# A change to a kernel

A Trainium2 kernel in raw Bass. Each change is traced through the code before it is run; then its result is given, and at the end why.

## The inputs

From the reference program:

~~~python
kernel_name = 'mk_perceiver_d2_seqx_r4_37ab73'
~~~

The reference program's inputs, by name, type and shape:

~~~text
x: float32 [16, 64, 256]
ctx_1024: float32 [16, 1024, 256]
mask_1x1xSxS2_bk0: bool [1, 1, 64, 1024]
L0_xattn_Wq: float32 [256, 256]
L0_xattn_bq: float32 [256]
L0_xattn_Wk: float32 [256, 256]
L0_xattn_bk: float32 [256]
L0_xattn_Wv: float32 [256, 256]
L0_xattn_bv: float32 [256]
L0_xattn_Wo: float32 [256, 256]
L0_xattn_bo: float32 [256]
L0_attn_Wq: float32 [1024, 256]
L0_attn_Wk: float32 [1024, 256]
L0_attn_Wv: float32 [1024, 256]
L0_attn_Wo: float32 [256, 1024]
L0_attn_q_gamma: float32 [64]
L0_attn_q_beta: float32 [64]
L0_attn_k_gamma: float32 [64]
L0_attn_k_beta: float32 [64]
L0_ffn_weights: float32 [256, 256]
L0_ffn_scale: float32 [256]
L0_ffn_bias: float32 [256]
L1_xattn_Wq: float32 [256, 256]
L1_xattn_bq: float32 [256]
L1_xattn_Wk: float32 [256, 256]
L1_xattn_bk: float32 [256]
L1_xattn_Wv: float32 [256, 256]
L1_xattn_bv: float32 [256]
L1_xattn_Wo: float32 [256, 256]
L1_xattn_bo: float32 [256]
L1_attn_ln1_g: float32 [256]
L1_attn_ln1_b: float32 [256]
L1_attn_ln2_g: float32 [256]
L1_attn_ln2_b: float32 [256]
L1_attn_rms_in_w: float32 [256]
L1_attn_Wq: float32 [256, 256]
L1_attn_Wk: float32 [256, 256]
L1_attn_Wv: float32 [256, 512]
L1_attn_conv_q_w: float32 [256, 4]
L1_attn_conv_k_w: float32 [256, 4]
L1_attn_conv_v_w: float32 [512, 4]
L1_attn_Wa: float32 [256, 4]
L1_attn_dt_bias: float32 [4]
L1_attn_A_log: float32 [4]
L1_attn_Wb: float32 [256, 4]
L1_attn_Wg: float32 [256, 512]
L1_attn_o_norm_w: float32 [128]
L1_attn_Wo: float32 [512, 256]
L1_attn_W2: float32 [256, 256]
L1_attn_b2: float32 [256]
L1_ffn_W1: float32 [8, 256, 1024]
L1_ffn_b1: float32 [8, 1024]
L1_ffn_W2: float32 [8, 1024, 256]
L1_ffn_b2: float32 [8, 256]
L1_ffn_Wr: float32 [256, 8]
L1_ffn_br: float32 [8]
~~~

## The kernel

This version passes the check below. Parts that the changes do not touch are left out, as marked.

~~~python
import concourse.bass as bass
from concourse import mybir
from contextlib import ExitStack, contextmanager
import numpy as np
F32 = mybir.dt.float32
BF16 = mybir.dt.bfloat16
U8 = mybir.dt.uint8
U32 = mybir.dt.uint32
ALU = mybir.AluOpType
ACT = mybir.ActivationFunctionType
AXX = mybir.AxisListType.X
P = 128
B, S, D = 16, 64, 256
SK = 1024
N = B * S
NT = N // P
# ... lines 17 to 35 left out
WX = D + 4
X_GATE, X_ROW, X_RS, X_NMR = D, D + 1, D + 2, D + 3
# ... lines 38 to 105 left out
def xt_scalar(act, s, banks, xt, scale=None, bias=None):
    for g in range(2):
        for k in range(KC):
            act.wait_ge(s.tp, 4 * (2 * g + k + 1))
            kw = {} if scale is None else dict(scale=scale[:, k:k + 1], bias=bias[:, k:k + 1])
            act.activation(xt[:, k, g * 512:(g + 1) * 512], banks[2 * g + k][:, :],
                           ACT.Copy if scale is None else ACT.Identity, **kw).then_inc(s.xt, 1)
def stage_abc(nc, c):
    with stage_semaphores(nc) as ctx:
# ... lines 115 to 219 left out
        W = sems("d_", "zero cleared loads fill out")
# ... lines 221 to 276 left out
        def _(pool):
# ... lines 278 to 296 left out
            with pool.Fori(0, steps_) as i:
                at = start_of(pool, i // B)
                pool.wait_ge(L["wfree"], i + 1)
                pool.nop(nofuse=True)
# ... lines 301 to 335 left out
        def exps(act, j, p, out_sem):
            for k in range(KC):
                i = act.activation(pr[:, p, j, k, :], s_bank[j][:, k * KW:(k + 1) * KW], ACT.Exp,
                                   bias=nms[:, p, j, k:k + 1], accum_out=rsum[:, p, 2 * j + k:2 * j + k + 1])
            i.then_inc(out_sem, 1)
        def keys_out(act, p, out_sem):
            for k in range(KC):
                i = act.activation(ks[:, p, k, :], k_bank[:, k * KW:(k + 1) * KW], ACT.Identity, bias=c.col("a_bk", k))
# ... lines 344 to 347 left out
        def _(act):
# ... lines 349 to 351 left out
            def rstd(N_, var, lv, rs, n):
                act.wait_ge(N_["mv"], n)
                act.activation(lv, var, ACT.Ln, bias=eps[:, 0:1]).then_inc(N_["lnv"], 1)
            def rstd2(N_, lv, rs, n):
                act.wait_ge(N_["lnv"], n)
                act.activation(rs, lv, ACT.Exp, scale=-0.5).then_inc(N_["rs"], 1)
# ... lines 358 to 367 left out
            with act.Fori(0, count_of(act)) as i:
                act.wait_ge(L["k"], i + 1)
                act.nop(nofuse=True)
                keys_out(act, 0, L["kev"])
                act.wait_ge(L["v"], i + 1)
                act.nop(nofuse=True)
                values_out(act, 0, L["vev"])
                for j in range(4):
                    act.wait_ge(L["nm"], 4 * i + (j + 1))
                    act.nop(nofuse=True)
# ... lines 378 to 406 left out
            def roots(g, ready, mid, done, t):
                act.wait_ge(ready, t + 1)
                act.activation(lss[:, g, :], ss[:, g, :], ACT.Ln, scale=1.0 / DA, bias=eps[:, 0:1]).then_inc(mid, 1)
                act.wait_ge(mid, t + 1)
                act.activation(rss[:, g, :], lss[:, g, :], ACT.Exp, scale=-0.5).then_inc(done, 1)
            def turned(dst, banks, ready, done, gname, bname, t):
                act.wait_ge(ready, t + 1)
                for i in range(2):
                    a = act.activation(dst[:, 4 * i:4 * i + 4, :].rearrange("p a n -> p (a n)"), banks[i][:, :],
                                       ACT.Identity, scale=c.col(gname, 0), bias=c.col(bname, 0))
                a.then_inc(done, 1)
            def fill_out(i):
                act.wait_ge(W["fill"], i + 1)
                src = q_banks[i % 2][:, :]
                if i < 4:
                    act.activation(c.dk[:, i // 2, (i % 2) * 512:(i % 2 + 1) * 512], src, ACT.Identity,
                                   bias=c.col("d_bk", i // 2)).then_inc(W["out"], 1)
# ... lines 424 to 480 left out
        def _(dve):
# ... lines 482 to 562 left out
            with dve.Fori(0, count_of(dve)) as i:
                b, u = i % B, i // B
                dve.wait_ge(L["nmkept"], i + 1)
                dve.nop(nofuse=True)
                for j in range(4):
                    dve.wait_ge(Lsc[j], i + 1)
                    dve.nop(nofuse=True)
# ... lines 570 to 579 left out
                for g in range(3):
                    dve.wait_ge(L["tp"], 3 * i + (g + 1))
                    dve.nop(nofuse=True)
# ... lines 583 to 589 left out
                dve.nop(nofuse=True)
# ... lines 591 to 598 left out
            dve.nop(nofuse=True)
# ... lines 600 to 683 left out
            for t in range(NT + 1):
# ... lines 685 to 703 left out
                if 0 < t <= NT:
                    xs = c.x[:, t - 1, :]
                    dve.wait_ge(U["oproj"], t)
                    dve.tensor_tensor(xs, xs, k_banks[0][:, 0:D], ALU.add).then_inc(U["xout"], 1)
# ... lines 708 to 726 left out
        def _(pe):
# ... lines 728 to 813 left out
            with pe.Fori(0, count_of(pe)) as i:
                pe.wait_ge(L["ct"], 16 * i + 16)
                pe.nop(nofuse=True)
# ... lines 817 to 823 left out
                pe.nop(nofuse=True)
# ... lines 825 to 827 left out
                pe.nop(nofuse=True)
                scores(lambda j, k: qw[32 * j:32 * j + 32, k, :], 0, Lsc)
                for g in range(3):
# ... lines 831 to 833 left out
                    pe.nop(nofuse=True)
# ... lines 835 to 839 left out
                pe.nop(nofuse=True)
# ... lines 841 to 880 left out
            for b in range(1, B):
# ... lines 882 to 916 left out
                if b == 1:
                    pe.wait_ge(L["folded"], steps_ + 1)
                    pe.nop(nofuse=True)
# ... lines 920 to 1080 left out
def stage_d(nc, c):
    with stage_semaphores(nc) as ctx:
# ... lines 1083 to 1157 left out
        def _(act):
# ... lines 1159 to 1161 left out
            def queries_out(t):
                act.wait_ge(z["qproj"], t + 1)
                for k in range(KC):
                    for e in range(2):
                        a = act.activation(qbd[:, t % 2, k, :, e * S:(e + 1) * S],
                                           m_bank[:, 256 + k * P:256 + (k + 1) * P].rearrange("p (b s) -> p b s", s=S),
                                           ACT.Identity, scale=sc4[:, e:e + 1], bias=bq4[:, k, e:e + 1])
# ... lines 1169 to 1179 left out
            def root(n, t):
                act.wait_ge(z["cmv"], n)
                act.activation(lc[:, n - 1:n], w.mv[:, t, 1:2], ACT.Ln, bias=eps[:, 0:1]).then_inc(z["clv"], 1)
                act.wait_ge(z["clv"], n)
                act.activation(w.rs[:, t:t + 1], lc[:, n - 1:n], ACT.Exp, scale=-0.5).then_inc(z["crs"], 1)
# ... lines 1185 to 1192 left out
            for t in range(NT + 3):
# ... lines 1194 to 1207 left out
                if 1 < t < NT + 2:
                    u = t - 2
                    act.wait_ge(z["mv"], u + 1)
                    act.activation(lv[:, u % 2, 0:1], w.mv[:, u, 1:2], ACT.Ln, bias=eps[:, 0:1])
                    act.activation(lv[:, u % 2, 1:2], w.mv[:, u, 1:2], ACT.Ln, scale=1.0 + 1e-5, bias=eps[:, 1:2]
# ... lines 1213 to 1216 left out
                    act.activation(rs[:, u % 2, :], lv[:, u % 2, :], ACT.Exp, scale=-0.5).then_inc(z["rs"], 1)
# ... lines 1218 to 1222 left out
                if 0 < t <= NT:
# ... lines 1224 to 1228 left out
                    for k in range(KC):
                        a = act.activation(ot[:, u % 2, k, :].rearrange("p (b s) -> p b s", s=S), o2[:, :, k * S:(k + 1) * S],
                                           ACT.Identity, bias=c.col("d_bv", k))
                    a.then_inc(z["ot"], 1)
                if 1 < t < NT + 2:
# ... lines 1234 to 1237 left out
                    act.activation(lms[:, u % 2:u % 2 + 1], ms[:, u % 2:u % 2 + 1], ACT.Ln, scale=1.0 / D, bias=eps[:, 2:3]
                                   ).then_inc(z["lms"], 1)
                    act.wait_ge(z["lms"], u + 1)
                    act.activation(rms[:, u % 2:u % 2 + 1], lms[:, u % 2:u % 2 + 1], ACT.Exp, scale=-0.5).then_inc(z["rms"], 1)
        @block.vector
        def _(dve):
# ... lines 1244 to 1278 left out
            for t in range(NT + 3):
# ... lines 1280 to 1297 left out
                if 1 < t < NT + 2:
                    u = t - 2
                    xs = c.x[:, u, :]
                    dve.wait_ge(z["xbo"], u + 1)
                    dve.wait_ge(z["oproj"], u + 1)
                    dve.tensor_tensor(xs, xs, xp_bank[:, 256:512], ALU.add).then_inc(z["xout"], 1)
                    dve.wait_ge(z["xout"], u + 1)
                    dve.bn_stats(w.st[:, u, :], xs).then_inc(z["stats"], 1)
# ... lines 1306 to 1308 left out
                    dve.scalar_tensor_tensor(h0[:, u % 2, :], xs, w.mv[:, u, 0:1], c.row("e_g1"), ALU.subtract, ALU.mult
# ... lines 1310 to 1454 left out
def stage_e(nc, c):
    with stage_semaphores(nc) as ctx:
# ... lines 1457 to 1506 left out
        z = sems("eps proj tap part conv qkv gproj gate gw ab u eb ea re nabs ex den rden zz z2 po lp sp g dec sq ss ssq lrow lrt lsum lss graw rss irk bk rq2 "
                 "irep lc dabc kk kq scan lT aT lm bdz abd y yout zx x xt0 xt xbd vt bv dl de o osq oss oss2 osd orr ors on "
                 "og ogt ogs enc x1 xs st mv ve sd rs xn xtp xtd f2 b2 gel xout w2b cw w2g fst fmv fve flv frs ftp fxt flg lgs nmr ids ew")
# ... lines 1510 to 1534 left out
        def _(pool):
# ... lines 1536 to 1603 left out
            for i, t in enumerate(VT):
                pool.wait_ge(z["x1"], i + 1)
                pool.tensor_tensor(c.x[:, t, :], c.x[:, t, :], x1[:, t, :], ALU.add).then_inc(z["xs"], 1)
        @block.scalar
        def _(act):
# ... lines 1609 to 1611 left out
            act.activation(eb[:, :, :], ab[:, :, 4:8], ACT.Exp, scale=-1.0).then_inc(z["eb"], 1)
# ... lines 1613 to 1615 left out
            def tap(i):
# ... lines 1617 to 1621 left out
                act.activation(cv[:, i % 3, :, :].rearrange("p b s -> p (b s)"), ps[:, at:at + 1024], ACT.Copy,
                               scale=c.col("e_cw", 4 * m + 3)).then_inc(z["tap"], 1)
# ... lines 1624 to 1634 left out
            def inverse_lengths(g, src):
                act.activation(lss[:, g, :, :].rearrange("p t (c n) -> p t c n", c=2), src, ACT.Ln, scale=1.0 if g else 64.0, bias=eps[:, 1 - g:2 - g]).then_inc(z["lss"], 1)
                act.wait_ge(z["lss"], 2 - g)
                act.activation(rss[:, g, :, :], lss[:, g, :, :], ACT.Exp, scale=-1.0 if g else -0.5).then_inc(z["rss"], 1)
# ... lines 1639 to 1667 left out
            act.activation(dec[:, :, :], sp[:, :, :], ACT.Exp, scale=-1.0).then_inc(z["dec"], 1)
            act.activation(irk[:, :, :], lss[:, 1, :, :], ACT.Exp, scale=0.5).then_inc(z["irk"], 1)
# ... lines 1670 to 1717 left out
            def o_root(g):
                act.wait_ge(z["oss2"], g + 1)
                act.activation(osd[:, of_half(g)], oss[:, of_half(g)], ACT.Sqrt, scale=1.0 / VD, bias=eps[:, 0:1]
# ... lines 1721 to 1771 left out
            act.activation(xb[:, :, X_RS:X_RS + 1].rearrange("p t n -> p (t n)"), w.sd[:, :], ACT.Exp, scale=-0.5).then_inc(z["frs"], 1)
        @block.vector
        def _(dve):
# ... lines 1775 to 1913 left out
            def x_out(i):
                t = VT[i]
                dve.wait_ge(z["gel"], i + 1)
                dve.wait_ge(z["xs"], i + 1)
# ... lines 1918 to 1956 left out
            rs = xb[:, :, X_RS:X_RS + 1]
            dve.scalar_tensor_tensor(xb[:, :, X_NMR:X_NMR + 1].rearrange("p t n -> p (t n)"), w.mv[:, :, 0], -1.0,
# ... lines 1959 to 1963 left out
        def _(pe):
# ... lines 1965 to 2061 left out
            with pe.Fori(1, LEVELS - 1) as lv:
                pe.wait_ge(z["lm"], lv + 1)
                for g in range(4):
                    pe.wait_ge(z["x"], 4 * lv + g - 3)
                    pe.nop(nofuse=True)
                    product(Y[g], lm, x_, g).then_inc(z["y"], 1)
                for g in range(4):
                    pe.wait_ge(z["yout"], 4 * lv + g - 3)
                    pe.wait_ge(z["xt"], 4 * lv + g - 3)
                    pe.nop(nofuse=True)
# ... lines 2072 to 2170 left out
def stage_f(nc, c, out):
    with stage_semaphores(nc) as ctx:
# ... lines 2173 to 2184 left out
        wr, before, ones, tab, ids = c.f_small
# ... lines 2186 to 2188 left out
        place = tab[:, E + 2 * E * NT:].rearrange("p (s n) -> p s n", s=2)
        lb, sh, ex, cand, hot = (sb(n, [P, NT, E]) for n in "lb sh ex cand hot".split())
        posm, posh = (sb(n, [P, E, NT]) for n in "posm posh".split())
        mx, se, ix = (sb(n, [P, NT]) for n in "mx se ix".split())
        run = sb("run", [P, E * NT])
        cmp_ = sb("cmp", [P, E, NT])
        cnt = sb("cnt", [P, E])
        first = sb("first", [P, E + 1])
        pos = sb("pos", [P, NT])
        posi = sb("posi", [P, NT], U32)
        pick = sb("pick", [P, 2, NT, P])
        ends = sb("ends", [1, E], mybir.dt.int32)
        xs = sb("xs", [P, 4, WX])
        xsn = sb("xsn", [P, D])
        row = sb("row", [P, 1], U32)
        xts = sb("xts", [P, 2, KC, P])
        hb = sb("hb", [P, FC, P])
        yb = sb("yb", [P, D])
        hy = sb("hy", [P, D])
        z = sems("lb mx sh ex se rse cand ix hot tot rank run cmp cnt zero first posa posb posh pos posi pick xn picked ends scattered "
                 "xs0 xs nrm row rows_out xst xts hid act ypr yb2 yb stored")
        s_w = [sem(f"w{e}") for e in range(E)]
        block = ctx.enter_context(nc.Block())
        of_tile = lambda i: xs[:, bass.ds(i % 4, 1), :].rearrange("p b n -> p (b n)")
        def tiles(eng, body):
            eng.wait_ge(z["ends"], 1)
            at = 0
            for e in range(E):
                end = eng.value_load(ends[0:1, e:e + 1], min_val=e + 1, max_val=MAXT)
                with eng.Fori(at, end) as i:
                    body(e, i)
                at = end
            return at
        @block.sync
        def _(sp):
            sp.wait_ge(z["scattered"], 16 * NT)
            sp.dma_start(xs[:, 0:2, :], slots[0:2 * P, :].rearrange("(b p) d -> p b d", p=P)).then_inc(z["xs0"], 16)
            sp.dma_start(xs[:, 2, :], slots[2 * P:3 * P, :]).then_inc(z["xs"], 16)
            sp.wait_ge(z["xs"], 16)
            for e in range(3, E):
                if e > 4:
                    sp.wait_ge(s_w[e - 2], 32)
                sp.dma_start(w1[e], c.d["f_w1"][e, :, :].rearrange("(k p) n -> p k n", p=P)).then_inc(s_w[e], 16)
                sp.dma_start(w2[e], c.d["f_w2"][e, :, :].rearrange("(k p) n -> p k n", p=P)).then_inc(s_w[e], 16)
        @block.gpsimd
        def _(pool):
            pool.sem_inc(z["row"], 1)
            pool.dma_start(b2[:, :], c.d["f_b2"].partition_broadcast(P)).then_inc(z["stored"], 16)
            pool.wait_ge(z["rse"], 1)
            pool.wait_ge(z["posi"], 1)
            for t in range(NT):
                pool.indirect_dma_start(slots, bass.IndirectOffsetOnAxis(ap=posi[:, t:t + 1], axis=0),
                                        xb[:, t, :], None).then_inc(z["scattered"], 16)
            pool.wait_ge(z["xs0"], 16)
            def write(e, i):
                pool.wait_ge(z["nrm"], i + 1)
                pool.nop(nofuse=True)
                pool.wait_ge(z["stored"], i * 16 + 16)
                pool.nop(nofuse=True)
                pool.sem_inc(z["rows_out"], 1)
                pool.tensor_copy(row[:, :], of_tile(i)[:, X_ROW:X_ROW + 1].bitcast(U32)).then_inc(z["row"], 1)
                pool.wait_ge(z["row"], i + 2)
                pool.wait_ge(z["yb"], i + 2)
                pool.nop(nofuse=True)
                pool.indirect_dma_start(out, bass.IndirectOffsetOnAxis(ap=row[:, 0:1], axis=0), yb[:, :], None,
                                        bounds_check=N - 1, oob_is_err=False).then_inc(z["stored"], 16)
            end = tiles(pool, write)
            pool.wait_ge(z["stored"], end * 16 + 16)
            pool.nop(nofuse=True)
        @block.scalar
        def _(act):
            def normed(t0, t1):
                for t in range(t0, t1):
                    act.activation(xn[:, t, :], xb[:, t, 0:D], ACT.Identity, scale=xb[:, t, X_RS:X_RS + 1],
                                   bias=xb[:, t, X_NMR:X_NMR + 1]).then_inc(z["xn"], 1)
            normed(0, 2)
            act.wait_ge(z["sh"], 1)
            act.activation(ex[:, :, :], sh[:, :, :], ACT.Exp).then_inc(z["ex"], 1)
            normed(2, NT)
            act.preload_act_table_set("gelu_and_others")
# ... lines 2269 to 2280 stand in the diff
                act.dma_start(of_tile(i + 3), slots[bass.ds(i * P + 3 * P, P), :]).then_inc(z["xs"], 16)
            def hidden(e, i):
                for m in range(FC):
                    act.wait_ge(z["hid"], i * FC + (m + 1))
                    act.activation(hb[:, m, :], bank[m % 4][:, 0:P], ACT.Gelu, bias=c.col("f_b1", e * FC + m)
                                   ).then_inc(z["act"], 1)
                next_rows(i)
            end = tiles(act, hidden)
            act.wait_ge(z["xs"], end * 16 + 16)
            act.nop(nofuse=True)
        @block.vector
        def _(dve):
            dve.tensor_tensor(lb[:, :, :], lg[:, :, :], c.row("f_br").unsqueeze(1).to_broadcast([P, NT, E]), ALU.add
                              ).then_inc(z["lb"], 1)
            dve.memset(first[:, 0:1], 0.0).then_inc(z["zero"], 1)
            dve.wait_ge(z["lb"], 1)
            dve.reduce_max(mx[:, :], lb[:, :, :], AXX).then_inc(z["mx"], 1)
            dve.wait_ge(z["mx"], 1)
            dve.tensor_tensor(sh[:, :, :], lb[:, :, :], mx[:, :].unsqueeze(2).to_broadcast([P, NT, E]), ALU.subtract
                              ).then_inc(z["sh"], 1)
            dve.wait_ge(z["sh"], 1)
            dve.scalar_tensor_tensor(cand[:, :, :], sh[:, :, :], 0.0, iota.unsqueeze(1).to_broadcast([P, NT, E]),
                                     ALU.is_ge, ALU.mult).then_inc(z["cand"], 1)
            dve.wait_ge(z["cand"], 1)
            dve.tensor_reduce(ix[:, :], cand[:, :, :], AXX, ALU.min).then_inc(z["ix"], 1)
            dve.wait_ge(z["ix"], 1)
            dve.tensor_tensor(hot[:, :, :], cand[:, :, :], ix[:, :].unsqueeze(2).to_broadcast([P, NT, E]),
                              ALU.is_equal).then_inc(z["hot"], 1)
            dve.wait_ge(z["ex"], 1)
            dve.reduce_sum(se[:, :], ex[:, :, :], AXX).then_inc(z["se"], 1)
            dve.wait_ge(z["se"], 1)
            dve.reciprocal(xb[:, :, X_GATE:X_GATE + 1].rearrange("p t n -> p (t n)"), se[:, :]).then_inc(z["rse"], 1)
            dve.wait_ge(z["tot"], 1)
            dve.tensor_tensor_scan(run[:, :], again, bank[7][:, 0:E * NT], 0.0, ALU.mult, ALU.add).then_inc(z["run"], 1)
            dve.wait_ge(z["run"], 1)
            by_expert = run[:, :].rearrange("p (e t) -> p e t", e=E)
            dve.tensor_tensor(cmp_[:, :, :], by_expert[:, :, NT - 1:NT].to_broadcast([P, E, NT]), over,
                              ALU.is_gt).then_inc(z["cmp"], 1)
            dve.wait_ge(z["rank"], 1)
            dve.tensor_tensor(posm[:, :, :], by_expert, bank[5][:, 0:E * NT].rearrange("p (e t) -> p e t", e=E),
                              ALU.add).then_inc(z["posa"], 1)
            dve.wait_ge(z["cmp"], 1)
            dve.reduce_sum(cnt[:, :], cmp_[:, :, :], AXX).then_inc(z["cnt"], 1)
            dve.wait_ge(z["cnt"], 1)
            dve.wait_ge(z["zero"], 1)
            dve.tensor_tensor_scan(first[:, 1:E + 1], ones[:, 0:E], cnt[:, :], 0.0, ALU.mult, ALU.add).then_inc(z["first"], 1)
            dve.wait_ge(z["first"], 1)
            dve.wait_ge(z["posa"], 1)
            dve.scalar_tensor_tensor(posm[:, :, :], first[:, 0:E].unsqueeze(2).to_broadcast([P, E, NT]), float(P),
                                     posm[:, :, :], ALU.mult, ALU.add).then_inc(z["posb"], 1)
            dve.wait_ge(z["posb"], 1)
            dve.tensor_tensor(posh[:, :, :], posm[:, :, :], hot[:, :, :].rearrange("p t e -> p e t"), ALU.mult).then_inc(z["posh"], 1)
            dve.wait_ge(z["posh"], 1)
            dve.reduce_sum(pos[:, :], posh[:, :, :].rearrange("p e t -> p t e"), AXX).then_inc(z["pos"], 1)
            dve.wait_ge(z["pos"], 1)
            dve.tensor_copy(posi[:, :], pos[:, :]).then_inc(z["posi"], 1)
            for s in range(2):
                for g in range(2):
                    half = slice(4 * g, 4 * g + 4)
                    dve.tensor_tensor(pick[:, s, half, :], place[:, s:s + 1, :].to_broadcast([P, 4, P]),
                                      pos[:, half].unsqueeze(2).to_broadcast([P, 4, P]), ALU.is_equal).then_inc(z["pick"], 1)
            dve.tensor_copy(ends[:, :], first[0:1, 1:E + 1]).then_inc(z["ends"], 1)
            for k in range(KC):
                dve.wait_ge(z["picked"], 1)
                m = dve.tensor_copy(xts[:, 0, k, :], bank[4 + 2 * k][:, 0:P])
            m.then_inc(z["xts"], 1)
            dve.wait_ge(z["picked"], 2)
            dve.tensor_copy(xsn[:, :], bank[7][:, 0:D]).then_inc(z["nrm"], 1)
            dve.sem_inc(z["yb"], 1)
            dve.sem_inc(z["yb2"], 1)
            dve.wait_ge(z["stored"], 16)
            def out_(e, i):
                dve.wait_ge(z["xst"], i + 2)
                dve.tensor_scalar(xts[:, bass.ds((i + 1) % 2, 1), :, :].rearrange("p b k n -> p (b k n)"), bank[4][:, 0:D],
                                  1.0, None, ALU.mult).then_inc(z["xts"], 1)
                dve.wait_ge(z["ypr"], i + 1)
                dve.wait_ge(z["yb"], i + 1)
                dve.tensor_tensor(hy[:, :], bank[5][:, 0:D], b2[:, e * D:(e + 1) * D], ALU.add).then_inc(z["yb2"], 1)
                dve.wait_ge(z["yb2"], i + 2)
                dve.wait_ge(z["rows_out"], i + 1)
                dve.nop(nofuse=True)
# ... lines 2362 to 2367 stand in the diff
            warm(pe, c, bank[0][:, 0:P], 14)
            pe.wait_ge(z["hot"], 1)
            by_expert = hot[:, :, :].rearrange("p t e -> p e t")
            pe.matmul(bank[7][:, 0:E * NT].rearrange("p (e t) -> p e t", e=E), ones[:, :], by_expert, start=True, stop=True
                      ).then_inc(z["tot"], 1)
            pe.matmul(bank[5][:, 0:E * NT].rearrange("p (e t) -> p e t", e=E), before[:, :], by_expert, start=True, stop=True
                      ).then_inc(z["rank"], 1)
            warm(pe, c, bank[0][:, 0:P], 22)
            for g in range(2):
                pe.wait_ge(z["pick"], g + 1)
                pe.wait_ge(z["xn"], 4 * g + 4)
                for t in range(4 * g, 4 * g + 4):
                    for k in range(KC):
                        m = pe.matmul(bank[4 + 2 * k][:, 0:P], xn[:, t, k * P:(k + 1) * P], pick[:, 0, t, :], start=(t == 0),
                                      stop=(t == NT - 1))
            m.then_inc(z["picked"], 1)
            for t in range(NT):
                if t % 4 == 0:
                    pe.wait_ge(z["pick"], 3 + t // 4)
                m = pe.matmul(bank[7][:, 0:D], pick[:, 1, t, :], xn[:, t, :], start=(t == 0), stop=(t == NT - 1))
            m.then_inc(z["picked"], 1)
            def turn():
                for k in range(KC):
                    m = pe.transpose(bank[4][:, k * P:(k + 1) * P], xsn[:, k * P:(k + 1) * P], c.ident[:, :])
                m.then_inc(z["xst"], 1)
            def tile(e, i):
                pe.wait_ge(z["xts"], i + 1)
                for m in range(FC):
                    pe.wait_ge(z["act"], i * FC + (m + 1))
                    for kk in range(KC):
                        j = pe.matmul(bank[m % 4][:, 0:P], w1[e][:, kk, m * P:(m + 1) * P],
                                      xts[:, bass.ds(i % 2, 1), kk, :].rearrange("p b n -> p (b n)"),
                                      start=(kk == 0), stop=(kk == KC - 1))
                    j.then_inc(z["hid"], 1)
                pe.wait_ge(z["yb2"], i + 1)
                for m in range(FC):
                    if m == 4:
                        pe.wait_ge(z["nrm"], i + 1)
                        turn()
                    pe.wait_ge(z["act"], i * FC + (m + 5))
                    j = pe.matmul(bank[5][:, 0:D], hb[:, m, :], w2[e][:, m, :], start=(m == 0), stop=(m == FC - 1))
                j.then_inc(z["ypr"], 1)
            def body(e, i):
                if e > 2:
                    pe.wait_ge(s_w[e], 32)
                tile(e, i)
            tiles(pe, body)
def build(nc, d, out):
    ctx = ExitStack()
    with ctx:
        c = Names()
        c.d = d
        c.slots = nc.dram_tensor("slots", ((MAXT + 3) * P, WX), F32, kind="Internal").ap()
        def sb(name, shape, dt=F32):
            return ctx.enter_context(nc.sbuf_tensor(name, shape, dt))
        c.xb = sb("x", [P, NT, WX])
        c.x = c.xb[:, :, 0:D]
        c.xn = sb("xnorm", [P, NT, D])
        c.ident = sb("ident", [P, P])
        c.identb = sb("identb", [P, P], BF16)
        c.eo = sb("evenodd", [P, 2])
        c.cols = sb("cols", [P, NCOLS])
        c.rows = sb("rows", [P, NROWS])
        c.w = Names()
        c.w.st = sb("ln_st", [P, NT, 6])
        c.w.mv = sb("ln_mv", [P, NT, 2])
        c.w.ve = sb("ln_ve", [P, NT])
        c.w.sd = sb("ln_sd", [P, NT])
        c.w.rs = sb("ln_rs", [P, NT])
        c.col = lambda n, i: c.cols[:, COLS[n][0] + i:COLS[n][0] + i + 1]
        c.row = lambda n, i=0, m=None: c.rows[:, ROWS[n][0] + i:ROWS[n][0] + i + (m or ROWS[n][1])]
        c.f_small = [ctx.enter_context(nc.sbuf_tensor(f"f_{n}", shape, dt)) for n, shape, dt in (
            ("wr", [P, KC, E], F32), ("before", [P, P], F32), ("ones", [P, P], F32), ("tab", [P, NTAB_F], F32),
            ("ids", [P, NT], U32))]
        c.lg = sb("logits", [P, NT, E])
        with ExitStack() as held_d:
            def sb_d(name, shape, dt=F32):
                return held_d.enter_context(nc.sbuf_tensor(name, shape, dt))
            c.dk = sb_d("d_k", [P, KC, N])
            c.dv = sb_d("d_v", [P, NT, 2, D])
# ... lines 2448 to 2543 left out
~~~

## The check

Each version is built for the chip and then run in the instruction-level simulator with its race detector on. The run must end, and the outputs must be finite and agree with the reference within bounds. A version can fail by a data race, a semaphore race, a deadlock, NaN or inf, wrong values, a read of memory that it has not written, or a refusal by the build. The simulator fills memory that was never written with NaN and refuses most reads of bytes that still belong to an earlier tile.

## Change 1, to the kernel above

~~~diff
--- before.py
+++ after.py
@@ -2269,12 +2269,7 @@
             act.sem_inc(z["act"], 4)
             act.sem_inc(z["xst"], 1)
             def next_rows(i):
-                act.wait_ge(z["xs"], i * 16 + 16)
-                act.wait_ge(z["xst"], i + 2)
-                act.nop(nofuse=True)
-                a = of_tile(i + 2)
-                act.activation(xsn[:, :], a[:, 0:D], ACT.Identity, scale=a[:, X_RS:X_RS + 1], bias=a[:, X_NMR:X_NMR + 1]
-                               ).then_inc(z["nrm"], 1)
+                act.wait_ge(z["scattered"], 16 * NT)
                 act.wait_ge(z["yb"], i + 1)
                 act.wait_ge(z["row"], i + 1)
                 act.nop(nofuse=True)
@@ -2362,6 +2357,11 @@
                 kept = of_tile(i)
                 dve.scalar_tensor_tensor(yb[:, :], hy[:, :], kept[:, X_GATE:X_GATE + 1], kept[:, 0:D], ALU.mult, ALU.add
                                          ).then_inc(z["yb"], 1)
+                dve.wait_ge(z["xs"], i * 16 + 16)
+                dve.nop(nofuse=True)
+                a = of_tile(i + 2)
+                dve.tensor_scalar(xsn[:, :], a[:, 0:D], a[:, X_RS:X_RS + 1], a[:, X_NMR:X_NMR + 1], ALU.mult, ALU.add
+                                  ).then_inc(z["nrm"], 1)
             tiles(dve, out_)
         @block.tensor
         def _(pe):
~~~

### Trace

1. The diff, hunk by hunk.
 - Hunk 1, ACT `next_rows(i)`: removes the waits on `xs` (16i+16) and `xst` (i+2), and the activation that wrote `xsn` from `of_tile(i + 2)` and incremented `nrm`. Adds a wait on `scattered` at 16·NT. Keeps the waits on `yb` and `row` and the DMA into `of_tile(i + 3)` that increments `xs` by 16.
 - Hunk 2, DVE `out_(e, i)`: after the `yb` write, adds a wait on `xs` at 16i+16, a nop, and a `tensor_scalar` into `xsn` from `of_tile(i + 2)` that increments `nrm`.

2. Is `xsn` still protected from being overwritten early? PE `turn()` of tile i reads it after `nrm` i+1 and raises `xst` to i+2, counting ACT's initial `sem_inc`. DVE opens `out_` with `dve.wait_ge(z["xst"], i + 2)`, well before the new write. For i=0 the transpose of tile 1 is complete at `xst`=2, and only then does tile 2 enter `xsn`. The opening wait closes this.

3. Are the `nrm` counts right? The DVE copy from `bank[7]` gives 1, and `out_(0)` gives 2. PE tile 1 waits for 2 and Pool `write(1)` waits for 2. At a middle trip i=3, `out_(3)` gives 5 and PE tile 4 waits for 5. The counts agree, with one producer engine.

4. Operands of the new instruction: `xsn`, `a[:, 0:D]` and two [P,1] scalars are all fp32 in SBUF, both scalars of one dtype. The result is x·rs + nmr, the same formula as the removed Identity activation. `a` uses the dynamic slice already used for `kept`. Legal.

5. Does DVE's new wait close a cycle? For i=0 it needs `xs` 16, which SP's load of tile 2 supplies. For i=1 it needs 32, from ACT's DMA 0, which needs `yb` 1 and `row` 1, both initial increments. For i=3 it needs 64, from DMA 2, which needs `yb` 3 (`out_(1)`) and `row` 3 (`write(1)`, which needs `nrm` 2 from `out_(0)`). All of these lie earlier, including on the last trip. No cycle.

6. Is the slot that DMA i overwrites free? `of_tile(i + 3)` is slot (i−1)%4. `kept` of tile i−1 was read before `yb` reached i+1. Pool's row copy finished at `row` i+1. The new `xsn` read of tile i−1 ran in `out_(i-3)`, earlier on DVE; `out_(i-2)` could not pass its `xst` wait until PE had that result through `nrm`. Free. The DRAM read of `slots` is ordered after the scatters by the added `scattered` wait, which replaces the path lost through SP's `xs` load.

7. What did the removed `act.wait_ge(z["xs"], i * 16 + 16)` order besides the activation? It proved that the previous load on `xs` had landed before ACT issued the next one.
 - At i=0, SP has issued `xs[:, 2, :]` on `xs`. ACT now issues DMA 0 into `xs[:, 3, :]` on the same semaphore after `scattered`, `yb` ≥ 1, `row` ≥ 1 and the hidden-phase waits.
 - `yb` 1 is DVE's `sem_inc`, and `row` 1 is Pool's `sem_inc` at its start. `hid` comes from PE, which depends on `xts` 1, the weights and `act`.
 - Does any of these imply that SP's load finished? PE waits for `s_w[e]` only when e > 2, so the first tiles of experts 0 to 2 carry no such link. Pool's `xs0` wait concerns a different load. None does.

8. Consequence at i=0: two DMAs totalling 32 increments can be in flight while DVE waits for `xs` 16, and SP's own `sp.wait_ge(z["xs"], 16)` has the same exposure. The Trainium skill's DMA page states that a DMA's increments arrive engine by engine, so with two DMAs sharing a semaphore a threshold can pass before the earlier one has landed. DVE could then read tile 2 partly stale.

9. Middle trip, i=3: ACT issues DMA 3 knowing `yb` 4, that is, the `yb` write of `out_(2)`. That write precedes DVE's wait for `xs` 48 in the same trip. PE's completed tile 2 used `nrm` 3, from `out_(1)`, which proves only `xs` 32. DMAs 1 and 2 may still be pending when DMA 3 starts, while DVE's wait for 64 in `out_(3)` is meant to show that DMA 2 landed. The overlap recurs every trip. ACT's final wait for end·16+16 is the full total and is sound.

10. Weighing: data placement, counts and formula hold, and no deadlock appears. The fault is the loss of serialisation on `xs`: DVE's wait at 16i+16 can be met by increments of DMA i instead of the intended load. It is missing from the ordering on every schedule. The unordered read of `of_tile(i + 2)` is its consequence and could be reported as a data race instead, while wrong values need unlucky timing. The forecast is a semaphore race on `xs`, at the first trip.

Verdict before the run: it fails with a semaphore race (chance of passing: 6 in 100).

### Result

The version failed with a semaphore race.

~~~text
SemaphoreRace: Activation (I-8510) increments semaphore 127:f_xs from 16 to 32 and is not ordered after SP (I-8003)'s wait for it >= 16, which can be met by SP (I-8001) (incremented it to 16) and also by this update: on hardware the wait may pass after either.
~~~

## Trying a fix

Steps 7 and 8 found this: Activation (I-8510), the load into `of_tile(i + 3)` at i=0, raises f_xs from 16 to 32 unordered against I-8001's increment and I-8003's wait. A repair must restore the wait on `xs` before each load, leaving the normalisation on DVE.

~~~diff
--- before.py
+++ after.py
@@ -2271,4 +2271,5 @@
             def next_rows(i):
                 act.wait_ge(z["scattered"], 16 * NT)
+                act.wait_ge(z["xs"], i * 16 + 16)
                 act.wait_ge(z["yb"], i + 1)
                 act.wait_ge(z["row"], i + 1)
~~~

Load i now starts only after `xs` has reached 16i+16, so its increment is ordered after every increment that SP's wait and DVE's wait in `out_(i)` count. ACT needs only SP's load and its own earlier loads, so no cycle forms, and the final total end·16+16 is unchanged. The `nrm` and `xst` handshakes order each new reader of a slot before its reuse. A second, hidden fault in the moved `xsn` write is the remaining risk, and it looks small. Chance of passing: 93 in 100.

The patched version passed the check.

The run confirms that the restored wait clears the report; the patched version was not run on a chip. It cures the fault. It gives up overlap between successive loads on `xs`, and keeps the normalisation on DVE. "A repair must restore the wait" is too strong: an ACT wait for `nrm` at i+2 would order load i too. The kept `scattered` wait is now redundant, since SP's `xs` load already follows it.

## Why change 1 failed

The deciding rule is in the Trainium skill's DMA page: two DMAs in flight on one semaphore can fill a count before the earlier has landed. Before the change, ACT's own wait on `xs` kept each of its loads behind the full count of the previous one. A chip could be harmed too, since DVE might read `of_tile(2)` partly unloaded and turn wrong rows into `xsn`; this was not run on one.

The trace in hindsight. The forecast was right. Step 7 decided it by asking what the removed `xs` wait ordered besides the activation, and by finding no other path from SP's load to ACT's first one. Step 8 named SP's own wait, the one in the message. Step 10 put DVE's wait first; the message does not name it, but its exposure is real in the code.

The deciding steps 7 and 8 hold and rest on printed lines. Recounted: `xs` 64 comes from ACT's load at i=2, `nrm` 3 from `out_(1)` proves that the count on `xs` reached 32, which shows that SP's load and load 0 have landed only when the loads are serialised, and slot (i−1)%4 is free at `yb` i+1 and `row` i+1.

The result settles which kind of report comes first, left open in step 10 as a possible data race. The pass of the patched version fits the closings of steps 2 to 5 and the slot order of step 6. It does not show that step 6's `scattered` wait is needed, because the restored `xs` wait supplies the same order through SP's load. The fp32 claim of step 4 rests on the default dtype of `sb` in `stage_f`, whose definition is not printed.

To carry over. When a consumer moves to another engine and its DMA semaphore wait moves with it, check whether that wait also kept the old engine's next DMA on the same semaphore from starting before the previous one had landed.
